# A change to a kernel

A Trainium2 kernel in raw Bass. Each change is traced through the code before it is run; then its result is given, and at the end why.

## The inputs

From the reference program:

~~~python
kernel_name = 'mk_rec_standalone_d1_rec_r8_ae1014'
_drawn_inputs = setup_inputs
def setup_inputs(seed: int=0):
    np.random.seed(seed)
    _w = jnp.asarray
    def _rec_inputs():
        import jax
        import jax.numpy as jnp
        _rk = jax.random.key(seed)
        r_x0 = -0.000520686 + 1.00062 * jax.random.normal(jax.random.fold_in(_rk, 1), (2048, 32, 32), jnp.float32)
        return r_x0
    r_x0 = _rec_inputs()
    def _L0_rec_setup():
        import jax, jax.numpy as jnp
        import numpy as np
        B, M, D = (256, 32, 32)
        H1, H2 = (128, 64)
        def _cin_layer(x0, x, kernel):
            m = x0.shape[1]
            h_prev = x.shape[1]
            W = kernel.reshape(m, h_prev, kernel.shape[1])
            return jnp.einsum('bmd,bhd,mho->bod', x0, x, W)
        key = jax.random.key(seed)
        ks = jax.random.split(key, 5)
        x0 = jax.random.normal(ks[0], (B, M, D), dtype=jnp.float32)
        k1 = jax.random.normal(ks[1], (M * M, M), dtype=jnp.float32) * 0.05
        k2 = jax.random.normal(ks[2], (M * M, H1), dtype=jnp.float32) * 0.05
        k3 = jax.random.normal(ks[3], (M * H1, H2), dtype=jnp.float32) * 0.05
        kf = jax.random.normal(ks[4], (M + H1 + H2, 1), dtype=jnp.float32) * 0.05
        return {'x0': x0, 'k1': k1, 'k2': k2, 'k3': k3, 'kf': kf}
    _L0_rec_all = _L0_rec_setup()
    _L0_rec_in = {k: v for k, v in _L0_rec_all.items() if k in ('k1', 'k2', 'k3', 'kf')}
    del _L0_rec_all
    return {'r_x0': r_x0, 'L0_rec_k1': _L0_rec_in['k1'], 'L0_rec_k2': _L0_rec_in['k2'], 'L0_rec_k3': _L0_rec_in['k3'], 'L0_rec_kf': _L0_rec_in['kf']}
def setup_inputs(seed=0):
    import zlib
    import numpy as np
    out = dict(_drawn_inputs(seed))
    spreads = {}
    factors = {}
    for name, (base, spread) in spreads.items():
        noise = np.random.default_rng([zlib.crc32(name.encode()), seed]).standard_normal(out[name].shape)
        drawn = base * np.exp(spread * noise) if base else spread * noise
        out[name] = jnp.asarray(drawn.astype(out[name].dtype))
    for name, factor in factors.items():
        out[name] = (out[name] * factor).astype(out[name].dtype)
    return out
~~~

## The kernel

This version passes the check below.

~~~python
from contextlib import ExitStack
import numpy as np
import concourse.bass as bass
from concourse import mybir
F32 = mybir.dt.float32
BF16 = mybir.dt.bfloat16
ALU = mybir.AluOpType
ACT = mybir.ActivationFunctionType
AX = mybir.AxisListType
B, M, D = 2048, 32, 32
H1, H2 = 128, 64
G = M
Q = 4
P = Q * M
CHUNK = 512
CHUNKS = 4
SLAB = CHUNKS * CHUNK
SLABS = B * D // SLAB
PAIR = SLAB // 2
BCH = CHUNK // D
WRAP = 2 * M - 1
NBUF = 4
PARTS = 3
K3_PARTS = 2
ZERO, A, B_, C = (0, 0), (9, 2), (6, 6), (7, 8)
UV, UW, VW, WW = range(4)
TILES = 4
FIRST = {UV: (ZERO, A), UW: (ZERO, B_), VW: (A, C), WW: (B_, C)}
SECOND = {UW: (ZERO, C), VW: (A, B_)}
HALFWAY = slice((Q - 1) * M, P)
ORDERS = (FIRST, {t: pair[::-1] for t, pair in FIRST.items()})
FEATS = slice(0, (Q - 1) * M)
KZ, KF2, KF1, PICK, FOLD = (slice(*ends) for ends in (
    (0, 4 * M), (4 * M, 4 * M + 1), (4 * M + 1, 4 * M + 2), (4 * M + 2, 8 * M + 2), (8 * M + 2, 9 * M + 2)))
def index(pair, q, i):
    return tuple((i + first + step * q) % M for first, step in pair)
def rows_of_tables():
    orders = [[index(FIRST[t], q, i) for q in range(Q) for i in range(M)] for t in range(TILES)]
    rows = [[a * M + c for a, c in o] for o in orders] + [[c * M + a for a, c in o] for o in orders]
    return np.array(rows + [[(p % M) * (M + 1) for p in range(P)]])
def selections():
    pick = np.zeros((M, Q, M), np.float32)
    fold = np.zeros((Q, M, M), np.float32)
    home, fix = {}, np.zeros((P, 2, 2, P), np.float32)
    for q in range(Q):
        for i in range(M):
            for m in index((B_, C), q, i):
                pick[m, q, i] += 1
                fold[q, i, m] -= 1
            for n, t in enumerate((UV, WW)):
                home[frozenset(index(FIRST[t], q, i))] = (n, q * M + i)
    for source, t in enumerate((UW, VW)):
        for q in range(Q):
            for i in range(M):
                n, row = home[frozenset(index(SECOND[t], q, i))]
                fix[q * M + i, n, source, row] += (1, 0.5)[n]
    return (np.tile(pick.reshape(M, P), (CHUNKS, 1)),
            fix.reshape(P, 4 * P), fold.reshape(P, M))
def small(kf, pick, fold):
    kz = np.zeros((P, FOLD.stop), np.float32)
    kz[0:H2, M] = kz[H2:, M + 1] = kf[M + H1:, 0]
    kz[:, 2 * M:KZ.stop] = np.tile(np.eye(M, dtype=np.float32), (Q, 2))
    kz[:, KF2] = kf[M:M + H1]
    kz[:, KF1] = np.tile(kf[0:M], (Q, 1))
    kz[:, PICK] = pick
    kz[:, FOLD] = fold
    return kz
def wait(engine, semaphore, value):
    if not isinstance(value, int) or value > 0:
        engine.wait_ge(semaphore, value)
def cin_kernel(nc, u_rows, v_rows, x_chunks, k1g, k2t, k3p, kz, fixes, out):
    with ExitStack() as ctx:
        def sb(name, shape, dt=F32):
            return ctx.enter_context(nc.sbuf_tensor(name, shape, dt))
        def pb(name, shape):
            return ctx.enter_context(nc.psum_tensor(name, shape, F32))
        def sem(name):
            return ctx.enter_context(nc.semaphore(name))
        us = [sb(f"u_{n}", [P, SLAB]) for n in range(NBUF)]
        vs = [sb(f"v_{n}", [P, SLAB]) for n in range(NBUF)]
        xc = [sb(f"xc_{n}", [P, CHUNK]) for n in range(NBUF)]
        split = [sb(f"split_{p}", [P, PARTS, CHUNK], BF16) for p in range(2)]
        low = [sb(f"low_{p}", [P, CHUNK]) for p in range(2)]
        feat = [sb(f"feat_{p}", [P, SLAB]) for p in range(2)]
        prod = [sb(f"prod_{p}", [P, TILES, SLAB]) for p in range(2)]
        xsb = [sb(f"xsb_{p}", [P, CHUNK]) for p in range(2)]
        xy = [sb(f"xy_{p}", [P, CHUNK]) for p in range(2)]
        k3s = us[NBUF - 1][:].rearrange("p (k h) -> p k h", h=H1)
        k2s = vs[NBUF - 1][:, 0:M * G]
        kzs = sb("kzs", [P, FOLD.stop])
        tt = prod[1][:, UW:, :].rearrange("p t n -> p (t n)")[:, 0:(M + WRAP) * 2 * M]
        t_places = tt.rearrange("p (c a) -> p c a", a=2 * M)
        vts = sb("vts", [P, H1])
        idle = sb("idle", [P, CHUNK], BF16)
        vk = sb("vk", [H1, 2 * M])
        k1s = sb("k1s", [P, 2 * TILES + 1, G])
        w = sb("w", [P, TILES, 2 * G])
        wf = sb("wf", [P, G])
        kf1 = kzs[:, KF1]
        picks = sb("picks", [P, P], BF16)
        fixs = sb("fixs", [P, 4 * P])
        ones = sb("ones", [P, CHUNKS])
        sums = sb("sums", [P, SLABS * BCH])
        result = sb("result", [CHUNKS, SLABS * BCH])
        acc = [[pb(f"acc_{p}_{h}", [P, CHUNK]) for h in range(2)] for p in range(2)]
        rot = pb("rot", [P, SLAB])
        vt_ps, v_ps, t_ps = acc[0][1][:, 0:H1], acc[1][1][:, 0:WRAP], acc[0][0]
        sum_ps = acc[1][1][:, P:2 * P].rearrange("p (t g) -> p t g", g=G)
        fixes_ps = acc[1][0][:, P:P + 4 * G].rearrange("p (n g) -> p n g", g=2 * G)
        fold_ps = [acc[1][0][0:M, 2 * G:3 * G], acc[1][1][2 * M:3 * M, 2 * G:3 * G]]
        rest_ps = acc[1][1][2 * M:, 2 * G:3 * G]
        k2_in, kz_in, k3_in = sem("k2_in"), sem("kz_in"), [sem(f"k3_in{n}") for n in range(K3_PARTS)]
        fix_in, k1_in = sem("fix_in"), sem("k1_in")
        first_in = [[sem(f"first_in{s}{half}") for half in range(2)] for s in range(2)]
        uv_in = [sem(f"uv_in{n}") for n in range(NBUF)]
        xc_in = [sem(f"xc_in{n}") for n in range(NBUF)]
        stored = sem("stored")
        idle_ready, ones_ready = sem("idle_ready"), sem("ones_ready")
        tt_cleared, wf_cleared = sem("tt_cleared"), sem("wf_cleared")
        vt_ready, vts_ready, v_done, v_ready = (sem(n) for n in ("vt_ready", "vts_ready", "v_done", "v_ready"))
        t_ready, tt_ready, sum_ready = sem("t_ready"), [sem(f"tt_ready{n}") for n in range(2)], sem("sum_ready")
        w_ready = [sem(f"w_ready{h}") for h in range(2)]
        fix_ready, fixed = sem("fix_ready"), sem("fixed")
        fold_ready = [sem(f"fold_ready{h}") for h in range(2)]
        wf_ready = [sem(f"wf_ready{h}") for h in range(2)]
        picks_ready = sem("picks_ready")
        high_ready, mid_ready = sem("high_ready"), sem("mid_ready")
        low_ready, split_ready = sem("low_ready"), sem("split_ready")
        first_split = sem("first_split")
        rot_ready = sem("rot_ready")
        uv_ready = sem("uv_ready")
        squares_ready = sem("squares_ready")
        products_ready = sem("products_ready")
        feat_ready = sem("feat_ready")
        first_feat = sem("first_feat")
        taken = sem("taken")
        acc_ready = sem("acc_ready")
        x1_ready = sem("x1_ready")
        x1_copied = sem("x1_copied")
        xy_ready = sem("xy_ready")
        sums_ready = sem("sums_ready")
        logits_ready, result_ready = sem("logits_ready"), [sem(f"result_ready{n}") for n in range(2)]
        block = ctx.enter_context(nc.Block())
        def rows_of(x, s, rows, columns, first=0, width=None):
            return bass.AP(tensor=x.tensor, offset=s * (P * columns) + first,
                           ap=[[columns, rows], [1, width or columns]])
        def diagonal(pair, q, turn):
            (c, dc), (a, da) = pair
            at = ((0 if turn else M) + c + dc * q) * 2 * M + a + da * q
            return tt[:, at:at + (M - 1) * (2 * M + 1) + 1:2 * M + 1]
        def place_t(copy, tiles, ready):
            for j in tiles:
                copy(t_places[quad(j), M + j:2 * M:Q, :], t_ps[quad(j), :].rearrange("p (c a) -> p c a", a=2 * M)
                     ).then_inc(ready, 1)
        def await_read(engine, it, n):
            if n % 2:
                engine.wait_ge(taken, 2 * it + (n + 1) // 2)
            else:
                wait(engine, acc_ready, NBUF * it + n)
        def pair(n):
            return slice(n * PAIR, (n + 1) * PAIR)
        def chunk(c):
            return slice(c * CHUNK, (c + 1) * CHUNK)
        def quad(c):
            return slice(c * M, (c + 1) * M)
        K3_COUNT = M // 2 // K3_PARTS
        LOGIT_PARTS = [(0, SLABS - 1), (SLABS - 1, SLABS)]
        @block.sync
        def _(sp):
            def load_xc(s, n):
                sp.dma_start(xc[n][:], rows_of(x_chunks, s, P, CHUNK)).then_inc(xc_in[n], 16)
            def load(s, n):
                sp.dma_start(us[n][:], rows_of(u_rows, s, P, SLAB)).then_inc(uv_in[n], 16)
                sp.dma_start(vs[n][:], rows_of(v_rows, s, P, SLAB)).then_inc(uv_in[n], 16)
            def load_halves(s, half):
                for r, x in ((us, u_rows), (vs, v_rows)):
                    sp.dma_start(r[s][:, pair(half)], rows_of(x, s, P, SLAB, half * PAIR, PAIR)
                                 ).then_inc(first_in[s][half], 16)
            for n in range(K3_PARTS):
                ks = slice(n * K3_COUNT, (n + 1) * K3_COUNT)
                sp.dma_start(k3s[:, ks, :], k3p[:, ks, :]).then_inc(k3_in[n], 16)
            load_xc(0, 0)
            sp.dma_start(k2s, k2t).then_inc(k2_in, 16)
            sp.dma_start(k1s[:], k1g).then_inc(k1_in, 16)
            load_halves(0, 1)
            sp.dma_start(fixs[:], fixes).then_inc(fix_in, 16)
            load_xc(1, 1)
            load_halves(0, 0)
            load_xc(2, 2)
            load_halves(1, 1)
            load_halves(1, 0)
            load_xc(3, 3)
            load(2, 2)
            sp.wait_ge(t_ready, 1)
            load(3, 3)
            def fetch(s, n):
                if isinstance(s, int) and s == NBUF:
                    sp.wait_ge(first_split, 1)
                else:
                    sp.wait_ge(split_ready, s - NBUF)
                load_xc(s, n)
                read = 4 * (s - NBUF + 1)
                sp.wait_ge(uv_ready, read)
                sp.wait_ge(products_ready, read)
                if isinstance(s, int) and s == NBUF:
                    sp.wait_ge(first_feat, 2)
                else:
                    sp.wait_ge(feat_ready, s - NBUF)
                load(s, n)
            for n in range(NBUF):
                fetch(NBUF + n, n)
            with sp.Fori(2, SLABS // NBUF) as it:
                for n in range(NBUF):
                    fetch(NBUF * it + n, n)
            for n, (s0, s1) in enumerate(LOGIT_PARTS):
                sp.wait_ge(result_ready[n], 1)
                sp.dma_start(bass.AP(tensor=out.tensor, offset=s0 * CHUNKS * BCH,
                                     ap=[[BCH, CHUNKS], [CHUNKS * BCH, s1 - s0], [1, BCH]]),
                             result[:, s0 * BCH:s1 * BCH].rearrange("c (s n) -> c s n", n=BCH)).then_inc(stored, 16)
            sp.wait_ge(stored, 32)
        @block.scalar
        def _(act):
            def square_w(s, p, n):
                nc.scalar.activation(prod[p][:, WW, pair(n)], rot[:, pair(n)], ACT.Square).then_inc(squares_ready, 1)
            def square_fields(s, p, n):
                wait(act, acc_ready, s - 1)
                nc.scalar.activation(feat[p][FEATS, :], us[n][FEATS, :], ACT.Square)
            def copy_fields(p, n):
                nc.scalar.copy(feat[p][quad(3), :], us[n][quad(3), :]).then_inc(feat_ready, 1)
            def square_half(half):
                act.wait_ge(first_in[0][half], 32)
                nc.scalar.activation(feat[0][FEATS, pair(half)], us[0][FEATS, pair(half)], ACT.Square)
            def copy_half(half):
                nc.scalar.copy(feat[0][quad(3), pair(half)], us[0][quad(3), pair(half)]).then_inc(first_feat, 1)
            def split_high(s, p, n):
                wait(act, rot_ready, s - 1)
                nc.scalar.activation(split[p][:, 0, :], xc[n][:], ACT.Copy).then_inc(high_ready, 1)
            def split_mid(s, p):
                act.wait_ge(low_ready, s + 1)
                nc.scalar.activation(split[p][:, 1, :], low[p][:], ACT.Copy).then_inc(mid_ready, 1)
            def take_x1(s, p):
                act.wait_ge(x1_ready, s + 1)
                wait(act, xy_ready, s - 1)
                nc.scalar.copy(xsb[p][:], acc[p][0][:]).then_inc(x1_copied, 1)
            act.dma_start(kzs[:], kz).then_inc(kz_in, 16)
            act.wait_ge(xc_in[0], 16)
            split_high(0, 0, 0)
            split_mid(0, 0)
            act.wait_ge(t_ready, 1)
            act.wait_ge(tt_cleared, 1)
            place_t(nc.scalar.copy, range(1, Q), tt_ready[1])
            act.wait_ge(rot_ready, 1)
            square_w(0, 0, 0)
            act.wait_ge(xc_in[1], 16)
            split_high(1, 1, 1)
            act.wait_ge(sum_ready, 1)
            nc.scalar.copy(w[:, :, G:2 * G], sum_ps).then_inc(w_ready[1], 1)
            act.wait_ge(products_ready, 2)
            square_w(0, 0, 1)
            split_mid(1, 1)
            square_half(1)
            copy_half(1)
            act.wait_ge(xc_in[2], 16)
            split_high(2, 0, 2)
            square_half(0)
            act.wait_ge(rot_ready, 2)
            square_w(1, 1, 0)
            split_mid(2, 0)
            copy_half(0)
            act.wait_ge(products_ready, 6)
            square_w(1, 1, 1)
            for half in range(2):
                act.wait_ge(first_in[1][half], 32)
            square_fields(1, 1, 1)
            def step(it, n):
                s = NBUF * it + n
                p, q = n % 2, (n + 1) % 2
                take_x1(s - 1, q)
                if not isinstance(s, int) or s + 1 < SLABS:
                    act.wait_ge(rot_ready, s + 2)
                    await_read(act, it, n)
                    square_w(s + 1, q, 0)
                    m, turn = (n + 1) % NBUF, it + (n + 1) // NBUF
                    wait(act, uv_in[m], 32 * turn + (32 if m > 1 else 0))
                    if not isinstance(s, int) or s < SLABS - 2:
                        after = (n + 2) % NBUF
                        act.wait_ge(xc_in[after], 16 * (it + (n + 2) // NBUF + 1))
                        split_high(s + 2, p, after)
                    if isinstance(s, int) and s == 1:
                        copy_fields(1, 1)
                        split_mid(3, 1)
                    square_fields(s + 1, q, m)
                    if n % 2 == 0:
                        copy_fields(q, m)
                    act.wait_ge(products_ready, 4 * (s + 1) + 2)
                    square_w(s + 1, q, 1)
                    if not isinstance(s, int) or 1 < s < SLABS - 2:
                        split_mid(s + 2, p)
                    if n % 2:
                        copy_fields(q, m)
            for n in range(1, NBUF):
                step(0, n)
            with act.Fori(1, SLABS // NBUF - 1) as it:
                for n in range(NBUF):
                    step(it, n)
            for n in range(NBUF):
                step(SLABS // NBUF - 1, n)
            take_x1(SLABS - 1, (SLABS - 1) % 2)
            s0, s1 = LOGIT_PARTS[0]
            act.wait_ge(logits_ready, 1)
            nc.scalar.copy(result[:, s0 * BCH:s1 * BCH], rot[0:CHUNKS, s0 * BCH:s1 * BCH]).then_inc(result_ready[0], 1)
        @block.gpsimd
        def _(pool):
            def multiply_uv(p, n, half):
                nc.gpsimd.tensor_tensor(prod[p][:, UV, pair(half)], us[n][:, pair(half)], vs[n][:, pair(half)],
                                        ALU.mult).then_inc(uv_ready, 2)
            def split_low(s, p, n):
                pool.wait_ge(high_ready, s + 1)
                nc.gpsimd.tensor_tensor(low[p][:], xc[n][:], split[p][:, 0, :], ALU.subtract).then_inc(low_ready, 1)
            def split_last(s, p):
                pool.wait_ge(mid_ready, s + 1)
                nc.gpsimd.tensor_tensor(split[p][:, 2, :], low[p][:], split[p][:, 1, :], ALU.subtract
                                        ).then_inc(split_ready, 1)
            nc.gpsimd.memset(tt, 0.0).then_inc(tt_cleared, 1)
            pool.wait_ge(k1_in, 16)
            nc.gpsimd.tensor_tensor(w[:, :, 0:G], k1s[:, 0:TILES, :], k1s[:, TILES:2 * TILES, :], ALU.add
                                    ).then_inc(w_ready[0], 1)
            for half in (1, 0):
                pool.wait_ge(first_in[0][half], 32)
                multiply_uv(0, 0, half)
                if half == 1:
                    split_low(1, 1, 1)
                    split_last(1, 1)
            split_low(2, 0, 2)
            def step(it, n):
                s = NBUF * it + n
                if isinstance(s, int) and s + 1 == SLABS:
                    return
                m, turn = (n + 1) % NBUF, it + (n + 1) // NBUF
                wait(pool, uv_in[m], 32 * turn + (32 if m > 1 else 0))
                await_read(pool, it, n)
                for half in (1, 0):
                    if isinstance(s, int) and s == 0:
                        pool.wait_ge(first_in[1][half], 32)
                    multiply_uv((n + 1) % 2, m, half)
                    if isinstance(s, int) and s == 0:
                        if half == 1:
                            split_last(2, 0)
                    elif half == 1 and (not isinstance(s, int) or s < SLABS - 2):
                        split_low(s + 2, n % 2, (n + 2) % NBUF)
                if not isinstance(s, int) or 1 <= s < SLABS - 2:
                    split_last(s + 2, n % 2)
            for n in range(NBUF):
                step(0, n)
            with pool.Fori(1, SLABS // NBUF - 1) as it:
                for n in range(NBUF):
                    step(it, n)
            for n in range(NBUF):
                step(SLABS // NBUF - 1, n)
        @block.vector
        def _(dve):
            nc.vector.memset(idle[:], 0.0).then_inc(idle_ready, 1)
            nc.vector.memset(wf[:], 0.0).then_inc(wf_cleared, 1)
            nc.vector.memset(ones[:], 0.0).then_inc(ones_ready, 1)
            dve.wait_ge(ones_ready, 1)
            for c in range(CHUNKS):
                nc.vector.memset(ones[quad(c), c:c + 1], 1.0).then_inc(ones_ready, 1)
            dve.wait_ge(kz_in, 16)
            nc.vector.tensor_copy(vk[:, WRAP:], kzs[:, KF2]).then_inc(v_ready, 1)
            nc.vector.tensor_copy(picks[:], kzs[:, PICK]).then_inc(picks_ready, 1)
            def split_low(s):
                dve.wait_ge(high_ready, s + 1)
                nc.vector.tensor_tensor(low[s][:], xc[s][:], split[s][:, 0, :], ALU.subtract).then_inc(low_ready, 1)
            def split_last(s):
                dve.wait_ge(mid_ready, s + 1)
                nc.vector.tensor_tensor(split[s][:, 2, :], low[s][:], split[s][:, 1, :], ALU.subtract
                                        ).then_inc(first_split, 1)
            split_low(0)
            dve.wait_ge(vt_ready, 1)
            nc.vector.tensor_copy(vts[:], vt_ps).then_inc(vts_ready, 1)
            dve.wait_ge(v_done, 1)
            nc.vector.tensor_copy(vk[:, 0:WRAP], v_ps).then_inc(v_ready, 1)
            split_last(0)
            def subtract_fixes():
                dve.wait_ge(fix_ready, 2)
                for n, (t, share) in enumerate(((UV, 1.0), (WW, 0.5))):
                    nc.vector.scalar_tensor_tensor(w[:, t, :], w[:, t, :], share, fixes_ps[:, n, :], ALU.mult,
                                                   ALU.subtract).then_inc(fixed, 1)
            def multiply_w(s, p, n, halves=(1, 0)):
                for half in halves:
                    if isinstance(s, int) and s < 2:
                        dve.wait_ge(first_in[s][half], 32)
                    if half == 0:
                        dve.wait_ge(squares_ready, 2 * s + 1)
                    for t, r in ((UW, us), (VW, vs)):
                        nc.vector.tensor_tensor(prod[p][:, t, pair(half)], rot[:, pair(half)], r[n][:, pair(half)],
                                                ALU.mult).then_inc(products_ready, 1)
            def multiply_xy(s, p):
                dve.wait_ge(x1_copied, s + 1)
                dve.wait_ge(acc_ready, s + 1)
                wait(dve, sums_ready, s - 1)
                nc.vector.scalar_tensor_tensor(xy[p][:], acc[p][1][:], kf1, xsb[p][:], ALU.add, ALU.mult
                                               ).then_inc(xy_ready, 1)
                dve.wait_ge(xy_ready, s + 1)
                nc.vector.tensor_reduce(sums[:, bass.ds(s * BCH, BCH)], xy[p][:].rearrange("p (b d) -> p b d", d=D),
                                        AX.X, ALU.add).then_inc(sums_ready, 1)
            dve.wait_ge(t_ready, 1)
            dve.wait_ge(tt_cleared, 1)
            place_t(nc.vector.tensor_copy, range(1), tt_ready[0])
            dve.wait_ge(rot_ready, 1)
            multiply_w(0, 0, 0, (1,))
            subtract_fixes()
            multiply_w(0, 0, 0, (0,))
            dve.wait_ge(wf_cleared, 1)
            dve.wait_ge(fold_ready[0], 1)
            nc.vector.tensor_tensor(wf[quad(0), :], k1s[quad(0), 2 * TILES, :], fold_ps[0], ALU.add
                                    ).then_inc(wf_ready[0], 1)
            dve.wait_ge(fold_ready[1], 1)
            nc.vector.tensor_copy(wf[2 * M:, :], rest_ps).then_inc(wf_ready[1], 1)
            def step(it, n):
                s = NBUF * it + n
                p, q = n % 2, (n + 1) % 2
                if not isinstance(s, int) or s >= 1:
                    multiply_xy(s - 1, q)
                if not isinstance(s, int) or s < SLABS - 1:
                    dve.wait_ge(rot_ready, s + 2)
                    m, turn = (n + 1) % NBUF, it + (n + 1) // NBUF
                    wait(dve, uv_in[m], 32 * turn + (32 if m > 1 else 0))
                    multiply_w(s + 1, q, m)
            for n in range(NBUF):
                step(0, n)
            with dve.Fori(1, SLABS // NBUF - 1) as it:
                for n in range(NBUF):
                    step(it, n)
            for n in range(NBUF):
                step(SLABS // NBUF - 1, n)
            multiply_xy(SLABS - 1, (SLABS - 1) % 2)
            s0, s1 = LOGIT_PARTS[1]
            dve.wait_ge(logits_ready, 2)
            nc.vector.tensor_copy(result[:, s0 * BCH:s1 * BCH], rot[0:CHUNKS, CHUNK:CHUNK + (s1 - s0) * BCH]
                                  ).then_inc(result_ready[1], 1)
        @block.tensor
        def _(pe):
            def rotate(p):
                for part in range(PARTS):
                    for c in range(CHUNKS):
                        mm = nc.tensor.matmul(rot[:, chunk(c)], picks[quad(c), :], split[p][quad(c), part, :],
                                              start=(part == 0), stop=(part == PARTS - 1))
                mm.then_inc(rot_ready, 1)
            def contract(s, h, p, tiles, first):
                for t in tiles:
                    if t == UV:
                        pe.wait_ge(uv_ready, 4 * s + 4)
                    elif t == WW:
                        pe.wait_ge(squares_ready, 2 * s + 2)
                    else:
                        pe.wait_ge(products_ready, 4 * s + (3 if t == UW else 4))
                    for c in range(CHUNKS):
                        mm = nc.tensor.matmul(acc[p][h][quad(c), :], w[:, t, h * G:(h + 1) * G], prod[p][:, t, chunk(c)],
                                              start=(t == first), stop=(first is None and t == tiles[-1]),
                                              skip_group_check=True)
                return mm
            def features(p, opens=False):
                for h, rows in enumerate((slice(0, 2 * M), slice(2 * M, 4 * M))):
                    for c in range(CHUNKS):
                        mm = nc.tensor.matmul(acc[p][h][quad(c), :], wf[rows, :], feat[p][rows, chunk(c)], start=opens,
                                              stop=not opens, skip_group_check=True)
                    if h == 0 and not opens:
                        mm.then_inc(x1_ready, 1)
                if not opens:
                    mm.then_inc(acc_ready, 1)
            def fixes_of_w():
                for n in range(2):
                    for source, t in enumerate((UW, VW)):
                        at = (2 * n + source) * P
                        mm = nc.tensor.matmul(fixes_ps[:, n, :], fixs[:, at:at + P], w[:, t, :],
                                              start=(source == 0), stop=(source == 1))
                    mm.then_inc(fix_ready, 1)
            def tables_of_t():
                for t in range(TILES):
                    parts = [[(order[t], turn) for n, order in enumerate(ORDERS) if (n, t, q) != (1, VW, Q - 1)
                              for turn in range(1 + (order[t][0][0] + order[t][0][1] * q > 0))] for q in range(Q)]
                    for k in range(max(len(of) for of in parts)):
                        for q, of in enumerate(parts):
                            if k < len(of):
                                mm = nc.tensor.matmul(sum_ps[quad(q), t, :], diagonal(of[k][0], q, of[k][1]),
                                                      kzs[:, 2 * M:3 * M], start=(k == 0), stop=(k == len(of) - 1),
                                                      skip_group_check=True)
                mm.then_inc(sum_ready, 1)
            def fold(h):
                pe.wait_ge(fixed, 2)
                mm = nc.tensor.matmul(fold_ps[h], kzs[:, FOLD], w[:, WW, h * G:(h + 1) * G], start=True,
                                      stop=(h == 0), skip_group_check=True)
                if h == 1:
                    nc.tensor.matmul(fold_ps[1], diagonal((ZERO, ZERO), 0, 0), kzs[:, 2 * M:3 * M], start=False,
                                     stop=True, skip_group_check=True)
                    mm = nc.tensor.matmul(rest_ps[M:, :], t_places[:, M:2 * M, WRAP], kzs[:, 2 * M:3 * M], start=True,
                                          stop=True, skip_group_check=True)
                mm.then_inc(fold_ready[h], 1)
            def logits(n):
                s0, s1 = LOGIT_PARTS[n]
                nc.tensor.matmul(rot[0:CHUNKS, n * CHUNK:n * CHUNK + (s1 - s0) * BCH], ones[:],
                                 sums[:, s0 * BCH:s1 * BCH], start=True, stop=True).then_inc(logits_ready, 1)
            def keep_clock_up(bank, count):
                for _ in range(count):
                    nc.tensor.matmul(bank[:], idle[:, 0:P], idle[:], start=True, stop=True)
            pe.wait_ge(idle_ready, 1)
            keep_clock_up(acc[1][0], 10)
            pe.wait_ge(kz_in, 16)
            for n in range(K3_PARTS):
                pe.wait_ge(k3_in[n], 16)
                for j in range(K3_COUNT):
                    k = n * K3_COUNT + j
                    mm = nc.tensor.matmul(vt_ps[quad(k % Q), :], kzs[:, M - 2 * k:2 * M - 2 * k], k3s[:, k, :],
                                          start=(k < Q), stop=(k >= M // 2 - Q), skip_group_check=True)
                if n == 0:
                    keep_clock_up(acc[1][0], 3)
            mm.then_inc(vt_ready, 1)
            keep_clock_up(acc[1][0], 2)
            pe.wait_ge(vts_ready, 1)
            nc.tensor.matmul(v_ps, vts[:], kzs[:, 2 * M:2 * M + WRAP], start=True, stop=True).then_inc(v_done, 1)
            keep_clock_up(acc[1][0], 2)
            pe.wait_ge(v_ready, 2)
            pe.wait_ge(k2_in, 16)
            for c in range(M):
                at = c // Q * 2 * M
                mm = nc.tensor.matmul(t_ps[quad(c % Q), at:at + 2 * M], k2s[:, c * G:(c + 1) * G], vk[:],
                                      start=True, stop=True, skip_group_check=True)
            mm.then_inc(t_ready, 1)
            keep_clock_up(acc[0][1], 2)
            pe.wait_ge(picks_ready, 1)
            pe.wait_ge(first_split, 1)
            rotate(0)
            pe.wait_ge(tt_ready[0], 1)
            pe.wait_ge(tt_ready[1], 3)
            tables_of_t()
            for h in range(2):
                pe.wait_ge(w_ready[h], 1)
            pe.wait_ge(fix_in, 16)
            fixes_of_w()
            fold(0)
            contract(0, 0, 0, (WW,), WW)
            fold(1)
            contract(0, 1, 0, (WW,), WW)
            contract(0, 0, 0, (UW, VW), WW)
            pe.wait_ge(split_ready, 1)
            rotate(1)
            contract(0, 1, 0, (UW, VW), WW)
            contract(0, 0, 0, (UV,), WW)
            contract(0, 1, 0, (UV,), WW).then_inc(taken, 1)
            pe.wait_ge(first_feat, 2)
            for h in range(2):
                pe.wait_ge(wf_ready[h], 1)
            features(0)
            def step(it, n):
                s = NBUF * it + n
                p = n % 2
                if not isinstance(s, int) or s + 1 < SLABS:
                    pe.wait_ge(split_ready, s + 1)
                    pe.wait_ge(products_ready, 4 * s + 4)
                    pe.wait_ge(squares_ready, 2 * s + 2)
                    rotate((n + 1) % 2)
                tiles = (UV, WW, UW, VW)
                wait(pe, xy_ready, s - 1)
                if isinstance(s, int) and s == 1:
                    for h in range(2):
                        contract(1, h, 1, (WW, UW, VW, UV), WW)
                    pe.wait_ge(feat_ready, 1)
                    features(1)
                    return
                if n % 2:
                    contract(s, 0, p, tiles, None).then_inc(x1_ready, 1)
                    contract(s, 1, p, tiles, None).then_inc(acc_ready, 1)
                    return
                contract(s, 0, p, tiles, UV)
                contract(s, 1, p, tiles[:-1], UV)
                pe.wait_ge(xy_ready, s)
                pe.wait_ge(feat_ready, s + 1)
                contract(s, 1, p, tiles[-1:], UV).then_inc(taken, 1)
                features(p)
                features(1 - p, opens=True)
            for n in range(1, NBUF):
                step(0, n)
            with pe.Fori(1, SLABS // NBUF - 1) as it:
                for n in range(NBUF):
                    step(it, n)
            for n in range(NBUF):
                step(SLABS // NBUF - 1, n)
            pe.wait_ge(ones_ready, 1 + CHUNKS)
            pe.wait_ge(sums_ready, SLABS - 1)
            logits(0)
            pe.wait_ge(sums_ready, SLABS)
            logits(1)
def kernel(r_x0, L0_rec_k1, L0_rec_k2, L0_rec_k3, L0_rec_kf):
    import concourse.bacc as bacc
    from concourse.bass_utils import run_bass_kernel_spmd
    x = np.asarray(r_x0).transpose(1, 0, 2).reshape(M, SLABS, SLAB).transpose(1, 0, 2)
    pick, fixes, fold = selections()
    k1g = np.asarray(L0_rec_k1)[rows_of_tables()]
    k1g[TILES + VW, HALFWAY] = 0
    def shifted(shift):
        first, step = shift
        return np.ascontiguousarray(x[:, [(i + first + step * q) % M for q in range(Q) for i in range(M)]])
    arrays = {
        "u_rows": shifted(ZERO),
        "v_rows": shifted(A),
        "x_chunks": np.ascontiguousarray(x.reshape(SLABS, M, CHUNKS, CHUNK).transpose(0, 2, 1, 3)),
        "k1g": np.ascontiguousarray(k1g.transpose(1, 0, 2)),
        "k2t": np.ascontiguousarray(np.asarray(L0_rec_k2).T),
        "k3p": np.ascontiguousarray(np.asarray(L0_rec_k3).reshape(M // 2, 2, H1, H2).transpose(1, 3, 0, 2)
                                    ).reshape(P, M // 2, H1),
        "kz": small(np.asarray(L0_rec_kf), pick, fold),
        "fixes": fixes,
    }
    nc = bacc.Bacc("TRN2", target_bir_lowering=False, num_devices=1)
    ins = [nc.dram_tensor(n, a.shape, mybir.dt.from_np(a.dtype), kind="ExternalInput").ap()
           for n, a in arrays.items()]
    out = nc.dram_tensor("logit", (B, 1), F32, kind="ExternalOutput").ap()
    cin_kernel(nc, *ins, out)
    return run_bass_kernel_spmd(nc, [arrays], core_ids=[0]).results[0]["logit"]
~~~

## The check

Each version is built for the chip and then run in the instruction-level simulator with its race detector on. The run must end, and the outputs must be finite and agree with the reference within bounds. A version can fail by a data race, a semaphore race, a deadlock, NaN or inf, wrong values, a read of memory that it has not written, or a refusal by the build. The simulator fills memory that was never written with NaN and refuses most reads of bytes that still belong to an earlier tile.

## Change 1, to the kernel above

~~~diff
--- before.py
+++ after.py
@@ -27,6 +27,7 @@
 TILES = 4
 FIRST = {UV: (ZERO, A), UW: (ZERO, B_), VW: (A, C), WW: (B_, C)}
 SECOND = {UW: (ZERO, C), VW: (A, B_)}
+LOWER, UPPER = slice(0, 2 * M), slice(2 * M, P)
 HALFWAY = slice((Q - 1) * M, P)
 ORDERS = (FIRST, {t: pair[::-1] for t, pair in FIRST.items()})
 FEATS = slice(0, (Q - 1) * M)
@@ -96,6 +97,7 @@
         k1s = sb("k1s", [P, 2 * TILES + 1, G])
         w = sb("w", [P, TILES, 2 * G])
         wf = sb("wf", [P, G])
+        wy = sb("wy", [2 * M, G])
         kf1 = kzs[:, KF1]
         picks = sb("picks", [P, P], BF16)
         fixs = sb("fixs", [P, 4 * P])
@@ -107,8 +109,8 @@
         vt_ps, v_ps, t_ps = acc[0][1][:, 0:H1], acc[1][1][:, 0:WRAP], acc[0][0]
         sum_ps = acc[1][1][:, P:2 * P].rearrange("p (t g) -> p t g", g=G)
         fixes_ps = acc[1][0][:, P:P + 4 * G].rearrange("p (n g) -> p n g", g=2 * G)
-        fold_ps = [acc[1][0][0:M, 2 * G:3 * G], acc[1][1][2 * M:3 * M, 2 * G:3 * G]]
-        rest_ps = acc[1][1][2 * M:, 2 * G:3 * G]
+        fold_ps = acc[1][0][0:2 * M, 2 * G:3 * G]
+        rest_ps = acc[1][1][:, 2 * G:3 * G]
         k2_in, kz_in, k3_in = sem("k2_in"), sem("kz_in"), [sem(f"k3_in{n}") for n in range(K3_PARTS)]
         fix_in, k1_in = sem("fix_in"), sem("k1_in")
         first_in = [[sem(f"first_in{s}{half}") for half in range(2)] for s in range(2)]
@@ -116,13 +118,13 @@
         xc_in = [sem(f"xc_in{n}") for n in range(NBUF)]
         stored = sem("stored")
         idle_ready, ones_ready = sem("idle_ready"), sem("ones_ready")
-        tt_cleared, wf_cleared = sem("tt_cleared"), sem("wf_cleared")
+        tt_cleared = sem("tt_cleared")
         vt_ready, vts_ready, v_done, v_ready = (sem(n) for n in ("vt_ready", "vts_ready", "v_done", "v_ready"))
         t_ready, tt_ready, sum_ready = sem("t_ready"), [sem(f"tt_ready{n}") for n in range(2)], sem("sum_ready")
         w_ready = [sem(f"w_ready{h}") for h in range(2)]
         fix_ready, fixed = sem("fix_ready"), sem("fixed")
         fold_ready = [sem(f"fold_ready{h}") for h in range(2)]
-        wf_ready = [sem(f"wf_ready{h}") for h in range(2)]
+        wf_ready, wy_ready = [sem(f"wf_ready{h}") for h in range(2)], sem("wy_ready")
         picks_ready = sem("picks_ready")
         high_ready, mid_ready = sem("high_ready"), sem("mid_ready")
         low_ready, split_ready = sem("low_ready"), sem("split_ready")
@@ -159,6 +161,10 @@
                 wait(engine, acc_ready, NBUF * it + n)
         def pair(n):
             return slice(n * PAIR, (n + 1) * PAIR)
+        def part(half):
+            return slice(half * CHUNK // 2, (half + 1) * CHUNK // 2)
+        def by_chunk(x):
+            return x[:].rearrange("p (c n) -> p c n", n=CHUNK)
         def chunk(c):
             return slice(c * CHUNK, (c + 1) * CHUNK)
         def quad(c):
@@ -227,6 +233,15 @@
                 nc.scalar.activation(feat[p][FEATS, :], us[n][FEATS, :], ACT.Square)
             def copy_fields(p, n):
                 nc.scalar.copy(feat[p][quad(3), :], us[n][quad(3), :]).then_inc(feat_ready, 1)
+            def square_odd_fields(s, p, n):
+                act.wait_ge(acc_ready, s - 1)
+                for half, rows in enumerate((FEATS, quad(0))):
+                    nc.scalar.activation(by_chunk(feat[p])[rows, :, part(half)], by_chunk(us[n])[rows, :, part(half)],
+                                         ACT.Square)
+            def copy_odd_fields(p, n):
+                for half, q in enumerate((3, 1)):
+                    copy = nc.scalar.copy(by_chunk(feat[p])[quad(q), :, part(half)], by_chunk(us[n])[quad(q), :, part(half)])
+                copy.then_inc(feat_ready, 1)
             def square_half(half):
                 act.wait_ge(first_in[0][half], 32)
                 nc.scalar.activation(feat[0][FEATS, pair(half)], us[0][FEATS, pair(half)], ACT.Square)
@@ -289,9 +304,11 @@
                     if isinstance(s, int) and s == 1:
                         copy_fields(1, 1)
                         split_mid(3, 1)
-                    square_fields(s + 1, q, m)
-                    if n % 2 == 0:
-                        copy_fields(q, m)
+                    if n % 2:
+                        square_fields(s + 1, q, m)
+                    else:
+                        square_odd_fields(s + 1, q, m)
+                        copy_odd_fields(q, m)
                     act.wait_ge(products_ready, 4 * (s + 1) + 2)
                     square_w(s + 1, q, 1)
                     if not isinstance(s, int) or 1 < s < SLABS - 2:
@@ -360,7 +377,6 @@
         @block.vector
         def _(dve):
             nc.vector.memset(idle[:], 0.0).then_inc(idle_ready, 1)
-            nc.vector.memset(wf[:], 0.0).then_inc(wf_cleared, 1)
             nc.vector.memset(ones[:], 0.0).then_inc(ones_ready, 1)
             dve.wait_ge(ones_ready, 1)
             for c in range(CHUNKS):
@@ -411,12 +427,12 @@
             multiply_w(0, 0, 0, (1,))
             subtract_fixes()
             multiply_w(0, 0, 0, (0,))
-            dve.wait_ge(wf_cleared, 1)
             dve.wait_ge(fold_ready[0], 1)
-            nc.vector.tensor_tensor(wf[quad(0), :], k1s[quad(0), 2 * TILES, :], fold_ps[0], ALU.add
+            nc.vector.tensor_tensor(wf[0:2 * M, :], k1s[0:2 * M, 2 * TILES, :], fold_ps, ALU.add
                                     ).then_inc(wf_ready[0], 1)
             dve.wait_ge(fold_ready[1], 1)
-            nc.vector.tensor_copy(wf[2 * M:, :], rest_ps).then_inc(wf_ready[1], 1)
+            nc.vector.tensor_copy(wf[2 * M:, :], rest_ps[2 * M:, :]).then_inc(wf_ready[1], 1)
+            nc.vector.tensor_copy(wy[:], rest_ps[0:2 * M, :]).then_inc(wy_ready, 1)
             def step(it, n):
                 s = NBUF * it + n
                 p, q = n % 2, (n + 1) % 2
@@ -460,15 +476,21 @@
                                               start=(t == first), stop=(first is None and t == tiles[-1]),
                                               skip_group_check=True)
                 return mm
-            def features(p, opens=False):
-                for h, rows in enumerate((slice(0, 2 * M), slice(2 * M, 4 * M))):
-                    for c in range(CHUNKS):
-                        mm = nc.tensor.matmul(acc[p][h][quad(c), :], wf[rows, :], feat[p][rows, chunk(c)], start=opens,
-                                              stop=not opens, skip_group_check=True)
-                    if h == 0 and not opens:
-                        mm.then_inc(x1_ready, 1)
-                if not opens:
-                    mm.then_inc(acc_ready, 1)
+            def feature(p, h, weights, rows, opens, columns=slice(0, CHUNK)):
+                for c in range(CHUNKS):
+                    mm = nc.tensor.matmul(acc[p][h][quad(c), columns], weights[rows, :],
+                                          by_chunk(feat[p])[rows, c, columns], start=opens, stop=not opens,
+                                          skip_group_check=True)
+                return mm
+            def features(p):
+                feature(p, 0, wf, quad(0), False).then_inc(x1_ready, 1)
+                feature(p, 1, wf, UPPER, False).then_inc(acc_ready, 1)
+            def features_of_two(p):
+                feature(p, 1, wf, UPPER, False)
+                feature(1 - p, 1, wy, LOWER, True, part(1))
+                feature(p, 0, wf, quad(1), False).then_inc(x1_ready, 1)
+                feature(1 - p, 0, wf, quad(0), True).then_inc(acc_ready, 1)
+                feature(1 - p, 1, wf, UPPER, True, part(0))
             def fixes_of_w():
                 for n in range(2):
                     for source, t in enumerate((UW, VW)):
@@ -489,13 +511,16 @@
                 mm.then_inc(sum_ready, 1)
             def fold(h):
                 pe.wait_ge(fixed, 2)
-                mm = nc.tensor.matmul(fold_ps[h], kzs[:, FOLD], w[:, WW, h * G:(h + 1) * G], start=True,
-                                      stop=(h == 0), skip_group_check=True)
+                for q in (0, 1) if h == 0 else (0, 2):
+                    mm = nc.tensor.matmul((fold_ps if h == 0 else rest_ps)[quad(q), :], kzs[:, FOLD],
+                                          w[:, WW, h * G:(h + 1) * G], start=True, stop=(h == 0), skip_group_check=True)
                 if h == 1:
-                    nc.tensor.matmul(fold_ps[1], diagonal((ZERO, ZERO), 0, 0), kzs[:, 2 * M:3 * M], start=False,
-                                     stop=True, skip_group_check=True)
-                    mm = nc.tensor.matmul(rest_ps[M:, :], t_places[:, M:2 * M, WRAP], kzs[:, 2 * M:3 * M], start=True,
-                                          stop=True, skip_group_check=True)
+                    for q in (0, 2):
+                        nc.tensor.matmul(rest_ps[quad(q), :], diagonal((ZERO, ZERO), 0, 0), kzs[:, 2 * M:3 * M],
+                                         start=False, stop=True, skip_group_check=True)
+                    for q in (1, 3):
+                        mm = nc.tensor.matmul(rest_ps[quad(q), :], t_places[:, M:2 * M, WRAP], kzs[:, 2 * M:3 * M],
+                                              start=True, stop=True, skip_group_check=True)
                 mm.then_inc(fold_ready[h], 1)
             def logits(n):
                 s0, s1 = LOGIT_PARTS[n]
@@ -551,6 +576,7 @@
             pe.wait_ge(first_feat, 2)
             for h in range(2):
                 pe.wait_ge(wf_ready[h], 1)
+            pe.wait_ge(wy_ready, 1)
             features(0)
             def step(it, n):
                 s = NBUF * it + n
@@ -577,8 +603,7 @@
                 pe.wait_ge(xy_ready, s)
                 pe.wait_ge(feat_ready, s + 1)
                 contract(s, 1, p, tiles[-1:], UV).then_inc(taken, 1)
-                features(p)
-                features(1 - p, opens=True)
+                features_of_two(p)
             for n in range(1, NBUF):
                 step(0, n)
             with pe.Fori(1, SLABS // NBUF - 1) as it:
~~~

### Trace

1. Hunks in order.
 - Constants `LOWER` (rows 0:64) and `UPPER` (rows 64:128).
 - SBUF `wy` [64, 32].
 - `fold_ps` becomes rows 0:64 of `acc[1][0]`, columns 64:96. `rest_ps` becomes all rows of `acc[1][1]`, columns 64:96.
 - Semaphore `wf_cleared` goes and `wy_ready` comes.
 - Helpers `part(half)` (256 columns) and `by_chunk`.
 - ScalarE: `square_odd_fields` and `copy_odd_fields`, used when n is even, so for odd slabs s+1 >= 3 in `feat[1]`.
 - VectorE: the `wf` memset goes, `wf[0:64]` comes from one add, and `wy` is a new copy.
 - TensorE: `feature`, `features`, `features_of_two`; `fold` gains extra quads; a wait on `wy_ready`; even steps call `features_of_two(p)`.

2. Space: SLABS = 32. The large buffers are `us` 32 KiB, `vs` 32, `xc` 8, `split` 6, `low` 4, `feat` 16, `prod` 64, `xsb` 4 and `xy` 4, in all 170 KiB. The small ones add about 12 KiB, and `wy` adds 128 bytes. That is far below 208 KiB.

3. Does the removed memset leave `wf` rows unwritten? `wf[0:2 * M, :]` is written from `k1s[0:2 * M, 2 * TILES, :]` plus `fold_ps`, and `wf[2 * M:, :]` from `rest_ps[2 * M:, :]`. All 128 rows have a writer. `wy[:]` comes from `rest_ps[0:2 * M, :]`. TensorE waits for both `wf_ready` semaphores and `wy_ready` before `features(0)`. Each VectorE instruction has one PSUM input, and PSUM reads begin on partition 0 or 64. Legal.

4. Does `fold` fill those PSUM rows? h=0 writes quads 0 and 1 of `fold_ps`, each started once and stopped. h=1 starts `rest_ps` quads 0 and 2, adds the diagonal with `start=False` on quads 0 and 2, and then starts quads 1 and 3. Clearing goes per bank and 32-partition quadrant, so the starts on quads 1 and 3 leave 0 and 2 alone. Between the start and the add on one quadrant there is no other start there. `sum_ps` in the same bank is already copied, because `w_ready[1]` is awaited earlier. `fixes_ps` is already read, by `pe.wait_ge(fixed, 2)`. The setup values are right.

5. Field layout. `u_rows` uses `ZERO`, so each quad of `us` holds the same 32 fields. For an odd slab >= 3, columns 0:256 of every chunk get squares in quads 0 to 2 and the plain field in quad 3. Columns 256:512 get squares in quad 0 and the plain field in quad 1. The intended y term is therefore `wf` UPPER on part 0 and `wy` LOWER on part 1. The x1 term uses quad 0 everywhere. Even slabs from 2 on use quad 1 squares with `wf[32:64]`, whose `k1s` rows repeat with period M. Algebraically consistent. Slab 1 still gets the full layout from `square_fields(1, 1, 1)` and `copy_fields(1, 1)`, and is closed by `features(1)`.

6. Is `feat[1]` overwritten while TensorE still reads it? For slab 5, `square_odd_fields` waits for `acc_ready` >= 4. The fourth increment is on the last contraction of step 3, which is issued after all of step 2's `features_of_two`. Matmuls complete in program order, so the readers of slab 3's features are done. For even slab 4 the wait is for 3, met by `feature(1 - p, 0, ...)` in step 2. The `feat[0]` readers, the first and third groups, precede it. Closed.

7. Do the increments still match? Each even step gives one `x1_ready` on the closing of `acc[p][0]` and one `acc_ready` after both `acc[p]` banks are finished. Odd steps are unchanged. VectorE may read `acc[p][1]` while the fifth group writes `acc[1 - p][1]`, a different bank. The start on `acc[1 - p][1]` follows `pe.wait_ge(xy_ready, s)`, which covers slab s-1's read. The counts hold.

8. Do two row tiles meet in one bank? Groups 2 (rows 0:64) and 5 (rows 64:128) both write `acc[1 - p][1]`. Groups 3 and 4 lie between, and group 3's quad 3 matmul needs array rows that group 2's quad 3 matmul uses. Starts are in program order, so an overlap is unlikely.

9. Written bits at step s=2 (p=0), opening slab 3 in `acc[1][1]`. Group 2 is `feature(1 - p, 1, wy, LOWER, True, part(1))`. For c=0 it writes `acc[1][1][0:32, 256:512]` with `start=opens`, which is True. The bits of the bank on that quadrant clear, then those of columns 256:512 are set. Group 5 is `feature(1 - p, 1, wf, UPPER, True, part(0))`. For c=0 it writes `acc[1][1][0:32, 0:256]`, again with start True. The Trainium skill's PSUM page states that the first-matmul flag clears the bits of the whole 2 KiB bank on the quadrants written, whichever bytes the matmul writes. The bank is 512 fp32 columns, so the bits of 256:512 are cleared and only 0:256 are set. The data in 256:512 stays, with its bits clear.

10. Does anything restore or avoid this? Step 3 runs `contract(s, 1, p, tiles, None)`, where `start=(t == first)` is False for every tile. The UV matmul covers all 512 columns: it adds on 0:256 and overwrites on 256:512. The latter loses the `wy` term, both squares and plain field. Later WW, UW and VW matmuls add onto the truncated sum. No line rebuilds it, and `skip_group_check=True` silences a group check. The same happens in all four quadrants.

11. Extent: odd slabs 3, 5, ..., 31, columns 256:512 of each chunk, which is 8 of 16 batch items per chunk. `multiply_xy` then computes x1 * (y + kf1) with y lacking its x2 weight term (from `kf2`) and its diagonal correction. These are full-size parts of the logit, finite but wrong for nearly a quarter of the outputs.

12. Weighing: waits, memory and operands hold in the places traced. The certain fault is the second start in the same bank and quadrant. It raises no error and occurs on every schedule. The forecast is finite wrong values; the remaining doubt is whether the simulator clears the bits over the whole bank as the chip does.

Verdict before the run: it gives wrong values (chance of passing: 7 in 100).

### Result

The version failed with a data race.

~~~text
PsumBankConflict: PSUM bank conflict (core 0): PE WRITE(acc_1_1) and the earlier PE WRITE(acc_1_1) both use PSUM bank 3, partitions 0-31, and nothing orders them: the earlier instruction is PE instruction #299 and engine PE is only synchronized with PE instructions through #262. PSUM collision: two Tensor Engine matmuls from different row tiles (stationary operands at SBUF partitions 0 and 64, tiling mode 64x32) write the same PSUM bank quadrant (partitions 0-31 and 0-31) without ordering. The PE array runs different row tiles of one tiling mode concurrently; on trn2 this is NRT error 1004 (PSUM_COLLISION) at 4 or more fp32 columns per matmul and silently wrong sums at 1-2 columns.
Prior Instruction I-1226 :  PE Matmult out=[dt.float32@acc_1_1_set+256:[[512, 32], [1, 256]]] in=[dt.float32@feat_1_set+256:[[2048, 64], [1, 256]], dt.float32@wy_set:[[32, 64], [1, 32]]] start_tensor_calc=True stop_tensor_calc=False tile_size=(64, 32) tile_position=(0, 0) 
Current Instruction I-1238 :  PE Matmult out=[dt.float32@acc_1_1_set:[[512, 32], [1, 256]]] in=[dt.float32@feat_1_set+131072:[[2048, 64], [1, 256]], dt.float32@wf_set+2048:[[32, 64], [1, 32]]] start_tensor_calc=True stop_tensor_calc=False tile_size=(64, 32) tile_position=(64, 0) 
~~~

## Trying a fix

Steps 8 and 9 name the pair: the earlier write is group 2 (`wy`, partition 0, columns 256:512), the current one group 5 (`wf`, partition 64, columns 0:256), both in `acc_1_1`. A repair here can put a completion wait or an explicit drain between them, and needs one bit clear for both parts.

~~~diff
--- before.py
+++ after.py
@@ -477,8 +477,8 @@
                                               skip_group_check=True)
                 return mm
-            def feature(p, h, weights, rows, opens, columns=slice(0, CHUNK)):
+            def feature(p, h, weights, rows, opens, columns=slice(0, CHUNK), joins=False):
                 for c in range(CHUNKS):
                     mm = nc.tensor.matmul(acc[p][h][quad(c), columns], weights[rows, :],
-                                          by_chunk(feat[p])[rows, c, columns], start=opens, stop=not opens,
+                                          by_chunk(feat[p])[rows, c, columns], start=opens and not joins, stop=not opens,
                                           skip_group_check=True)
                 return mm
@@ -486,10 +486,11 @@
                 feature(p, 0, wf, quad(0), False).then_inc(x1_ready, 1)
                 feature(p, 1, wf, UPPER, False).then_inc(acc_ready, 1)
-            def features_of_two(p):
+            def features_of_two(s, p):
                 feature(p, 1, wf, UPPER, False)
                 feature(1 - p, 1, wy, LOWER, True, part(1))
                 feature(p, 0, wf, quad(1), False).then_inc(x1_ready, 1)
                 feature(1 - p, 0, wf, quad(0), True).then_inc(acc_ready, 1)
-                feature(1 - p, 1, wf, UPPER, True, part(0))
+                pe.wait_ge(x1_ready, s + 1)
+                feature(1 - p, 1, wf, UPPER, True, part(0), joins=True)
             def fixes_of_w():
                 for n in range(2):
@@ -604,5 +605,5 @@
                 pe.wait_ge(feat_ready, s + 1)
                 contract(s, 1, p, tiles[-1:], UV).then_inc(taken, 1)
-                features_of_two(p)
+                features_of_two(s, p)
             for n in range(1, NBUF):
                 step(0, n)
~~~

Group 3's last matmul makes `x1_ready` reach s + 1, and it completes after group 2, so group 5 starts behind group 2. Its increment precedes the wait in program order, so no deadlock arises. Group 2's start clears the whole bank in each quadrant; group 5 then overwrites 0:256 and leaves 256:512 and its bits. The risk left is that the detector credits group 3's increment with less than everything issued before it, or a further hidden fault. Chance of passing: 86 in 100.

The patched version passed the check.

The run confirms that the wait and the single clear together pass the race detector and the value check; it was not run on a chip. The patch cures the fault and keeps the whole change. Waiting for `x1_ready` orders group 5 behind group 3 as well; a semaphore on group 2's last matmul would order it behind group 2 with less. `joins=True` was not tested alone, so the run does not prove what it adds.

## Why change 1 failed

The rule stands in both the message and the Trainium skill's PSUM page: row tiles of one tiling mode must not share a bank quadrant unsynchronised. Program order does not serve. In the original `features`, h=0 used rows 0:64 on `acc[p][0]` and h=1 rows 64:128 on `acc[p][1]`, so these two tiles did not share a bank.

The hazard is measured on trn2 at four or more columns. Whether this pair, with eleven matmuls between its two members, overlaps on a chip is unclear and not run. By the PSUM page the second `start` harms values on a chip anyway.

The trace in hindsight. The forecast was right that the version fails and wrong about how. Step 8 named the exact pair, groups 2 and 5 on `acc[1 - p][1]`, and closed it with "Starts are in program order, so an overlap is unlikely". It took start order and distance for synchronisation. The PSUM page leaves the ordering of different row tiles to software, and `features_of_two` had no wait. The operand rows `LOWER` and `UPPER`, both 64 deep, showed the tiles.

Steps 9 to 11 hold by the code and the PSUM page: 15 odd slabs, half of each, about 23 % of outputs; not run, since the race stopped first. The patched version lacks that fault: part(0) now has `start` False, so it overwrites where bits are clear and leaves the bits of 256:512 set. Step 12 ranked this value fault first and omitted the race; its statement that the waits hold in the places traced is false for the pair of step 8.

To carry over. When a change issues matmuls from different SBUF row ranges, list for each PSUM bank and quadrant the row tiles that write it, and require that a semaphore wait or an explicit drain covers the earlier write wherever different tiles of one mode meet. Where they belong to one accumulation, check also that only the first of them in each bank and quadrant carries `start`.
